# A change to a kernel

A Trainium2 kernel in Tile for eight cores. Each change is traced through the code before it is run; then its result is given, and at the end why.

## The inputs

From the reference program:

~~~python
kernel_name = 'mk_prb_d1_jaxref_r4_b32457'
~~~

The reference program's inputs, by name, type and shape, before any split over the cores:

~~~text
L0_attn_x: bfloat16 [4, 1024, 256]
L0_attn_Wq: bfloat16 [256, 256]
L0_attn_Wk: bfloat16 [256, 64]
L0_attn_Wv: bfloat16 [256, 64]
L0_attn_Wo: bfloat16 [256, 256]
L0_ffn_router_weight: bfloat16 [16, 256]
L0_ffn_router_bias: bfloat16 [16]
L0_ffn_w_gate: bfloat16 [16, 128, 256]
L0_ffn_w_up: bfloat16 [16, 128, 256]
L0_ffn_w_down: bfloat16 [16, 256, 128]
~~~

## The kernel

This version passes the check below.

~~~python
import concourse.bass as bass
import concourse.tile as tile
from concourse import mybir
from concourse.libnrt import (
    PhysicalAddress,
    get_dma_mask_from_physical,
    logical_to_physical_core_id,
)
BF = mybir.dt.bfloat16
F32 = mybir.dt.float32
ACTF = mybir.ActivationFunctionType
ALU = mybir.AluOpType
ENG = mybir.EngineType
AX = mybir.AxisListType
N_RANKS = 8
NJ = 4
NG = 4
NE = 16
def input_shard_spec():
    return {"L0_attn_x": (("core_a", "core_b"), "hbm", None)}
def _phys(arm, rank):
    first = arm.logical - arm.logical % N_RANKS
    return logical_to_physical_core_id(first + rank, arm.node_id_4 & 1, trn_type="TRN2")
def _send(tcc, arm, to_rank, sem, pairs):
    me, to = arm.pa.phys, _phys(arm, to_rank)
    mask = get_dma_mask_from_physical(me, to)
    pa = PhysicalAddress.from_phys(to)
    engines = [e for e in range(16) if mask >> e & 1]
    per = len(engines) // len(pairs)
    transfers = []
    for k, (src, dst) in enumerate(pairs):
        m = sum(1 << e for e in engines[k * per:(k + 1) * per])
        transfers.append(
            bass.RemoteDMATransfer(
                dma_engine_mask=m,
                srcs=[src],
                dsts=[bass.Dst(dst, rid=pa.rid, pnc=pa.pnc, write_sem=sem.sem)],
                alu_op=bass.HOSTGEN_ALU_COPY,
            )
        )
    tcc.remote_dma_fused(transfers)
def _n_engines(arm, frm, to):
    return bin(get_dma_mask_from_physical(_phys(arm, frm), _phys(arm, to))).count("1")
def kernel(tc, ins, outs):
    nc = tc.nc
    v, act, pe, pool, sp = nc.vector, nc.scalar, nc.tensor, nc.gpsimd, nc.sync
    out = outs[0]
    x_in = ins["L0_attn_x"]
    with (
        tc.sbuf_pool(name="const", bufs=1) as cp,
        tc.sbuf_pool(name="work", bufs=2) as wp,
        tc.sbuf_pool(name="prob", bufs=4) as prp,
        tc.psum_pool(name="ps_s", bufs=2) as ps_s,
        tc.psum_pool(name="ps_o", bufs=2) as ps_o,
        tc.psum_pool(name="ps_m", bufs=2) as ps_m,
        tc.tile_pool(name="dram", bufs=1, space=bass.MemoryType.DRAM) as dp,
    ):
        x_sb = cp.tile([128, NJ, 256], BF, name="x_sb")
        kvx = cp.tile([128, 2560], BF, name="kvx")
        kvo = cp.tile([128, 2560], BF, name="kvo")
        gath = cp.tile([128, NJ, N_RANKS, 256], BF, name="gath")
        for h in range(2):
            sp.dma_start(
                out=x_sb[64 * h:64 * h + 64],
                in_=x_in[0].rearrange("(p j) h -> p j h", j=NJ)[64 * h:64 * h + 64],
            )
        wk_sb = cp.tile([128, 2, 64], BF, name="wk_sb")
        wv_sb = cp.tile([128, 2, 64], BF, name="wv_sb")
        wq_sb = cp.tile([128, 2, 256], BF, name="wq_sb")
        act.dma_start(out=wk_sb[:], in_=ins["L0_attn_Wk"].rearrange("(c p) n -> p c n", p=128))
        act.dma_start(out=wq_sb[:], in_=ins["L0_attn_Wq"].rearrange("(c p) n -> p c n", p=128))
        act.dma_start(out=wv_sb[:], in_=ins["L0_attn_Wv"].rearrange("(c p) n -> p c n", p=128))
        rw_sb = cp.tile([NE, 256], BF, name="rw_sb")
        sp.dma_start(out=rw_sb[:], in_=ins["L0_ffn_router_weight"][:, :])
        bias_b = cp.tile([128, NE], BF, name="bias_b")
        sp.dma_start(out=bias_b[:], in_=ins["L0_ffn_router_bias"][:].partition_broadcast(128))
        wo_p = cp.tile([128, NG, 256], BF, name="wo_p")
        pool.memset(wo_p[:], 0.0)
        wg_n = cp.tile([128, NE, 256], BF, name="wg_n")
        wu_n = cp.tile([128, NE, 256], BF, name="wu_n")
        wd_n = cp.tile([128, NE, 2, 128], BF, name="wd_n")
        for q in range(4):
            es = slice(4 * q, 4 * q + 4)
            sp.dma_start(out=wg_n[:, es, :], in_=ins["L0_ffn_w_gate"][es].rearrange("e i h -> i e h"))
            sp.dma_start(out=wu_n[:, es, :], in_=ins["L0_ffn_w_up"][es].rearrange("e i h -> i e h"))
        for q in range(4):
            es = slice(4 * q, 4 * q + 4)
            for c in range(2):
                sp.dma_start(out=wd_n[:, es, c, :],
                             in_=ins["L0_ffn_w_down"][es, 128 * c:128 * c + 128, :].rearrange("e p i -> p e i"))
        wo_v = ins["L0_attn_Wo"].rearrange("(g h d) n -> h d g n", g=NG, h=4)
        for h in range(4):
            sp.dma_start(out=wo_p[32 * h:32 * h + 16, :, :], in_=wo_v[h])
        ident = cp.tile([128, 128], BF, name="ident")
        pool.memset(ident[:], 0.0)
        pool.affine_select(out=ident[:], in_=ident[:], compare_op=ALU.not_equal, fill=1.0,
                           base=0, pattern=[[-1, 128]], channel_multiplier=1)
        ones = cp.tile([128, 128], BF, name="ones")
        pool.memset(ones[:], 1.0)
        sel = cp.tile([128, 4], BF, name="sel")
        pool.memset(sel[:], 0.0)
        pool.affine_select(out=sel[:], in_=sel[:], compare_op=ALU.not_equal, fill=1.0,
                           base=-16, pattern=[[-32, 4]], channel_multiplier=1)
        wk_p = cp.tile([128, 2, NG, 4, 32], BF, name="wk_p")
        wq_p = cp.tile([128, 2, NG, 4, 32], BF, name="wq_p")
        pool.memset(wk_p[:], 0.0)
        pool.memset(wq_p[:], 0.0)
        v_own = kvo[:, 2048:].rearrange("p (j g d) -> p j g d", j=4, g=NG)
        pool.memset(kvo[:, 2048:], 1.0)
        for c in range(2):
            pool.tensor_copy(
                wk_p[:, c, :, :, 0:16],
                wk_sb[:, c, :].rearrange("p (g d) -> p g d", g=NG).unsqueeze(2).to_broadcast([128, NG, 4, 16]))
        for c in range(2):
            pool.tensor_copy(
                wq_p[:, c, :, :, 0:16].rearrange("p g h d -> p (g h) d"),
                wq_sb[:, c, :].rearrange("p (a d) -> p a d", d=16))
        st = cp.tile([128, NJ, 6], F32, name="st")
        mv = cp.tile([128, NJ, 2], F32, name="mv")
        for j in range(NJ):
            v.bn_stats(st[:, j, :], x_sb[:, j, :])
            v.bn_aggr(mv[:, j, :], st[:, j, :])
        std = cp.tile([128, NJ], F32, name="std")
        eps = cp.tile([128, 1], F32, name="eps")
        v.memset(eps[:], 1e-5)
        act.activation(std[:], mv[:, :, 1], ACTF.Sqrt, bias=eps[:, 0:1])
        rstd = cp.tile([128, NJ], F32, name="rstd")
        v.reciprocal(rstd[:], std[:])
        xn = cp.tile([128, NJ, 256], BF, name="xn")
        for j in range(NJ):
            v.tensor_scalar(xn[:, j, :], x_sb[:, j, :], mv[:, j, 0:1], rstd[:, j:j + 1],
                            op0=ALU.subtract, op1=ALU.mult)
        xnT = cp.tile([128, 2, 512], BF, name="xnT")
        pt = ps_m.tile([128, 2, 512], BF, name="pt", tag="m")
        for j in range(NJ):
            for c in range(2):
                pe.transpose(pt[:, c, 128 * j:128 * j + 128], xn[:, j, 128 * c:128 * c + 128], ident[:])
        v.tensor_copy(xnT[:, 0], pt[:, 0])
        act.copy(xnT[:, 1], pt[:, 1])
        qT = cp.tile([128, NG, 512], BF, name="qT")
        for g in range(NG):
            kp = ps_o.tile([128, 512], F32, name="kp", tag="o")
            for c in range(2):
                pe.matmul(kp[:], lhsT=wk_p[:, c, g].rearrange("p h d -> p (h d)"), rhs=xnT[:, c, :],
                          start=c == 0, stop=c == 1)
            act.copy(kvo[:, 512 * g:512 * g + 512], kp[:])
            qp = ps_m.tile([128, 512], F32, name="qp", tag="m")
            for c in range(2):
                pe.matmul(qp[:], lhsT=wq_p[:, c, g].rearrange("p h d -> p (h d)"), rhs=xnT[:, c, :],
                          start=c == 0, stop=c == 1)
            v.tensor_copy(qT[:, g, :], qp[:])
        vp = ps_o.tile([128, 4, 64], F32, name="vp", tag="o")
        for j in range(NJ):
            for c in range(2):
                pe.matmul(vp[:, j, :], lhsT=xnT[:, c, 128 * j:128 * j + 128], rhs=wv_sb[:, c, :],
                          start=c == 0, stop=c == 1)
        v.tensor_copy(v_own[:, :, :, 0:16], vp[:].rearrange("p j (g d) -> p j g d", g=NG))
        with tc.collective(replica_groups=[list(range(N_RANKS))], shared_outs=[kvx[:], gath[:]], sems=1 + NJ) as tcc:
            for arm in tc.SwitchCoreId([ENG.Pool], n=256):
                me = arm.logical % N_RANKS
                _send(tcc, arm, me ^ 1, tcc.sems[0],
                      [(kvo[:], kvx[:])])
            tcc.wait_inc(tcc.sems[0], 16, acquire=[kvx[:]])
            xT = cp.tile([128, 2, 512], BF, name="xT")
            rwT = cp.tile([128, 2, NE], BF, name="rwT")
            comb = cp.tile([128, NJ, NE], BF, name="comb")
            combT = cp.tile([NE, 512], BF, name="combT")
            cb = cp.tile([128, NE, 512], BF, name="cb")
            scr = dp.tile([NE, 512], BF, name="scr")
            def router_a():
                p1 = ps_m.tile([128, 2, 512], BF, name="p1", tag="m")
                for j in range(NJ):
                    for c in range(2):
                        pe.transpose(p1[:, c, 128 * j:128 * j + 128], x_sb[:, j, 128 * c:128 * c + 128], ident[:])
                v.tensor_copy(xT[:], p1[:])
                p2 = ps_m.tile([128, 2, NE], BF, name="p2", tag="m")
                for c in range(2):
                    pe.transpose(p2[:, c, :], rw_sb[:, 128 * c:128 * c + 128], ident[0:NE, 0:NE])
                v.tensor_copy(rwT[:], p2[:])
            def router_b():
                lp = ps_m.tile([128, NJ + 1, NE], F32, name="lp", tag="m")
                for j in range(NJ):
                    for c in range(2):
                        pe.matmul(lp[:, j, :], lhsT=xT[:, c, 128 * j:128 * j + 128], rhs=rwT[:, c, :],
                                  start=c == 0, stop=c == 1)
                for c in range(2):
                    pe.matmul(lp[:, NJ, :], lhsT=ones[:], rhs=rwT[:, c, :], start=c == 0, stop=c == 1)
                sh = [128, NJ, NE]
                cs = cp.tile([128, NE], F32, name="cs")
                v.tensor_copy(cs[:], lp[:, NJ, :])
                t1 = cp.tile(sh, F32, name="t1")
                v.tensor_tensor(t1[:], cs[:].unsqueeze(1).to_broadcast(sh), mv[:, :, 0:1].to_broadcast(sh), op=ALU.mult)
                t2 = cp.tile(sh, F32, name="t2")
                v.tensor_tensor(t2[:], lp[:, 0:NJ, :], t1[:], op=ALU.subtract)
                t3 = cp.tile(sh, F32, name="t3")
                v.tensor_tensor(t3[:], t2[:], rstd[:].unsqueeze(2).to_broadcast(sh), op=ALU.mult)
                th = cp.tile(sh, F32, name="th")
                act.activation(th[:], t3[:], ACTF.Tanh, scale=0.5)
                sc = cp.tile(sh, F32, name="sc")
                v.tensor_scalar(sc[:], th[:], 0.5, 0.5, op0=ALU.mult, op1=ALU.add)
                s = cp.tile(sh, F32, name="s")
                v.tensor_tensor(s[:], sc[:], bias_b[:].unsqueeze(1).to_broadcast(sh), op=ALU.add)
                s4 = s[:].rearrange("p j (g k) -> p (j g) k", k=4)
                pr = cp.tile([128, 16, 6], F32, name="pr")
                v.tensor_tensor(pr[:, :, 0:2], s4[:, :, 0:2], s4[:, :, 2:4], op=ALU.add)
                v.tensor_tensor(pr[:, :, 2:4], s4[:, :, 0:4:2], s4[:, :, 1:4:2], op=ALU.add)
                v.tensor_tensor(pr[:, :, 4:5], s4[:, :, 0:1], s4[:, :, 3:4], op=ALU.add)
                v.tensor_tensor(pr[:, :, 5:6], s4[:, :, 1:2], s4[:, :, 2:3], op=ALU.add)
                gs = cp.tile([128, NJ, 4], F32, name="gs")
                v.tensor_reduce(gs[:].rearrange("p j g -> p (j g)"), pr[:], axis=AX.X, op=ALU.max)
                sh4 = [128, NJ, 4, 4]
                other = gs[:].unsqueeze(2).to_broadcast(sh4)
                this = gs[:].unsqueeze(3).to_broadcast(sh4)
                c1 = cp.tile(sh4, F32, name="c1")
                v.tensor_tensor(c1[:], other, this, op=ALU.is_gt)
                c2 = cp.tile(sh4, F32, name="c2")
                v.tensor_tensor(c2[:], other, this, op=ALU.is_equal)
                v.tensor_tensor(c2[:], c2[:], tri[:].unsqueeze(1).to_broadcast(sh4), op=ALU.mult)
                v.tensor_tensor(c1[:], c1[:], c2[:], op=ALU.add)
                bt = cp.tile([128, NJ * 4], F32, name="bt")
                v.tensor_reduce(bt[:], c1[:].rearrange("p j g k -> p (j g) k"), axis=AX.X, op=ALU.add)
                gm = cp.tile([128, NJ * 4], F32, name="gm")
                v.tensor_scalar(gm[:], bt[:], 1.5, None, op0=ALU.is_lt)
                pen = cp.tile([128, NJ * 4], F32, name="pen")
                v.tensor_scalar(pen[:], gm[:], 1.0, 1e9, op0=ALU.subtract, op1=ALU.mult)
                mk = cp.tile([128, 16, 4], F32, name="mk")
                v.tensor_tensor(mk[:], s4, gm[:].unsqueeze(2).to_broadcast([128, 16, 4]), op=ALU.mult)
                v.tensor_tensor(mk[:], mk[:], pen[:].unsqueeze(2).to_broadcast([128, 16, 4]), op=ALU.add)
                mkj = mk[:].rearrange("p (j g) k -> p j (g k)", j=NJ)
                m8 = cp.tile([128, NJ, 8], F32, name="m8")
                rp = cp.tile([128, NJ, NE], F32, name="rp")
                for j in range(NJ):
                    v.max(m8[:, j, :], mkj[:, j, :])
                v.tensor_copy(m8[:, :, 4:8], m8[:, :, 0:1].to_broadcast([128, NJ, 4]))
                for j in range(NJ):
                    v.match_replace(rp[:, j, :], m8[:, j, :], mkj[:, j, :], -3e38)
                pk = cp.tile([128, NJ, NE], F32, name="pk")
                v.tensor_scalar(pk[:], rp[:], -1e38, None, op0=ALU.is_lt)
                ws = cp.tile([128, NJ, NE], F32, name="ws")
                v.tensor_tensor(ws[:], sc[:], pk[:], op=ALU.mult)
                wsum = cp.tile([128, NJ], F32, name="wsum")
                v.tensor_reduce(wsum[:], ws[:], axis=AX.X, op=ALU.add)
                v.tensor_scalar(wsum[:], wsum[:], 1e-20, 0.8, op0=ALU.add, op1=ALU.mult)
                wr = cp.tile([128, NJ], F32, name="wr")
                v.reciprocal(wr[:], wsum[:])
                v.tensor_tensor(comb[:], ws[:], wr[:].unsqueeze(2).to_broadcast(sh), op=ALU.mult)
            def router_c():
                p3 = ps_m.tile([NE, 512], BF, name="p3", tag="m")
                for j in range(NJ):
                    pe.transpose(p3[:, 128 * j:128 * j + 128], comb[:, j, :], ident[:])
                v.tensor_copy(combT[:], p3[:])
                sp.dma_start(out=scr[:], in_=combT[:])
                for q in range(4):
                    sp.dma_start(out=cb[:, 4 * q:4 * q + 4, :],
                                 in_=scr[4 * q:4 * q + 4, :].partition_broadcast(128))
            tri = cp.tile([128, 4, 4], F32, name="tri")
            pool.memset(tri[:], 1.0)
            pool.affine_select(out=tri[:], in_=tri[:], compare_op=ALU.is_gt, fill=0.0,
                               base=0, pattern=[[1, 4], [-1, 4]], channel_multiplier=0)
            wguT = cp.tile([128, NE, 4, 128], BF, name="wguT")
            wdT = cp.tile([128, NE, 2, 128], BF, name="wdT")
            def tr_gu(q):
                p = ps_m.tile([128, 2, 4, 128], BF, name="ptg", tag="m")
                for e2 in range(2):
                    e = 2 * q + e2
                    for c in range(2):
                        pe.transpose(p[:, e2, c, :], wg_n[:, e, 128 * c:128 * c + 128], ident[:])
                    for c in range(2):
                        pe.transpose(p[:, e2, 2 + c, :], wu_n[:, e, 128 * c:128 * c + 128], ident[:])
                v.tensor_copy(wguT[:, 2 * q:2 * q + 2], p[:])
            def tr_d(q):
                p = ps_m.tile([128, 4, 2, 128], BF, name="ptd", tag="m")
                for e4 in range(4):
                    for c in range(2):
                        pe.transpose(p[:, e4, c, :], wd_n[:, 4 * q + e4, c, :], ident[:])
                v.tensor_copy(wdT[:, 4 * q:4 * q + 4], p[:])
            hT = cp.tile([128, NE, 512], BF, name="hT")
            def expert(e):
                gp = ps_m.tile([128, 512], F32, name="gp", tag="m")
                for c in range(2):
                    pe.matmul(gp[:], lhsT=wguT[:, e, c, :], rhs=xnT[:, c, :], start=c == 0, stop=c == 1)
                th = wp.tile([128, 512], F32, name="thx")
                act.activation(th[:], gp[:], ACTF.Tanh, scale=0.5)
                up = ps_m.tile([128, 512], F32, name="up", tag="m")
                for c in range(2):
                    pe.matmul(up[:], lhsT=wguT[:, e, 2 + c, :], rhs=xnT[:, c, :], start=c == 0, stop=c == 1)
                a1 = wp.tile([128, 512], BF, name="a1")
                v.scalar_tensor_tensor(a1[:], th[:], 1.0, gp[:], op0=ALU.add, op1=ALU.mult)
                a2 = wp.tile([128, 512], BF, name="a2")
                v.tensor_tensor(a2[:], a1[:], up[:], op=ALU.mult)
                pool.tensor_tensor(hT[:, e, :], a2[:], cb[:, e, :], op=ALU.mult)
            on = cp.tile([128, NJ, NG, 128], BF, name="on")
            def post(j, ot):
                osb = wp.tile([128, NG, 128], BF, name="osb")
                v.tensor_copy(osb[:], ot[:])
                sm = ps_m.tile([128, 16], F32, name="sm", tag="m")
                for g in range(NG):
                    pe.matmul(sm[:, 4 * g:4 * g + 4], lhsT=osb[:, g, :], rhs=sel[:], start=True, stop=True)
                r = wp.tile([128, 16, 32], BF, name="r")
                rr = wp.tile([128, 16], F32, name="rr")
                v.reciprocal(rr[:], sm[:])
                v.tensor_copy(r[:], rr[:].unsqueeze(2).to_broadcast([128, 16, 32]))
                rb = ps_m.tile([128, NG, 128], F32, name="rb", tag="m")
                for g in range(NG):
                    pe.matmul(rb[:, g, :], lhsT=r[:, 4 * g:4 * g + 4, :].rearrange("p a b -> p (a b)"), rhs=ident[:],
                              start=True, stop=True)
                v.tensor_tensor(on[:, j], osb[:], rb[:], op=ALU.mult)
            def finish(j):
                y = ps_m.tile([128, 256], F32, name="y", tag="m")
                for e in range(NE):
                    pe.matmul(y[:], lhsT=hT[:, e, 128 * j:128 * j + 128], rhs=wdT[:, e].rearrange("p c i -> p (c i)"),
                              start=e == 0, stop=False)
                for g in range(NG):
                    pe.matmul(y[:], lhsT=on[:, j, g, :], rhs=wo_p[:, g, :], start=False, stop=g == NG - 1)
                ob = wp.tile([128, 256], BF, name="ob")
                v.tensor_tensor(ob[:], y[:], x_sb[:, j, :], op=ALU.add)
                for arm in tc.SwitchCoreId([ENG.Pool, ENG.SP], n=256):
                    me = arm.logical % N_RANKS
                    if me:
                        _send(tcc, arm, 0, tcc.sems[1 + j], [(ob[:], gath[:, j, me, :])])
                    else:
                        total = sum(_n_engines(arm, r, 0) for r in range(1, N_RANKS))
                        tcc.wait_inc(tcc.sems[1 + j], total, acquire=[gath[:, j]])
                        o_v = out.rearrange("b (s p j) h -> p (b s) j h", s=2, j=NJ)
                        sp.dma_start(out=o_v[:, 0, j, :], in_=ob[:])
                        sp.dma_start(out=o_v[:, 1:N_RANKS, j, :], in_=gath[:, j, 1:N_RANKS, :])
            tasks = {}
            def at(i, f, *a):
                tasks.setdefault(i, []).append((f, a))
            at(0, router_a)
            at(1, router_b)
            at(3, router_c)
            for q in range(8):
                at(4 + q, tr_gu, q)
            for q in range(4):
                at(12 + q, tr_d, q)
            for e in range(NE):
                at(14 + (e * 5) // 2, expert, e)
            for j in range(3):
                at(54 + 3 * j, finish, j)
            it = 0
            pend = None
            def av(pr_t, ot, j, s, g, hp):
                kv = kvo if s == 0 else kvx
                vv = kv[:, 2048:].rearrange("p (j g d) -> p j g d", j=4, g=NG)
                for c in range(4):
                    for h2 in range(2):
                        h = 2 * hp + h2
                        pe.matmul(ot[32 * h:32 * h + 32, g, :], lhsT=vv[:, c, g, :], rhs=pr_t[:, h2, c, :],
                                  start=(s == 0 and g == 0 and c == 0), stop=(s == 1 and g == NG - 1 and c == 3),
                                  skip_group_check=True)
            for j in range(NJ):
                ot = ps_o.tile([128, NG, 128], F32, name="ot", tag="o")
                for s in range(2):
                    for g in range(NG):
                        for hp in range(2):
                            kv = kvo if s == 0 else kvx
                            sc_t = ps_s.tile([128, 2, 4, 128], F32, name="sc_t", tag="s")
                            for c in range(4):
                                for h2 in range(2):
                                    h = 2 * hp + h2
                                    pe.matmul(sc_t[:, h2, c, :],
                                              lhsT=kv[32 * h:32 * h + 32, 512 * g + 128 * c:512 * g + 128 * c + 128],
                                              rhs=qT[32 * h:32 * h + 32, g, 128 * j:128 * j + 128],
                                              start=True, stop=True)
                            if pend is not None:
                                av(*pend)
                            pr_t = prp.tile([128, 2, 4, 128], BF, name="pr_t")
                            act.activation(pr_t[:].rearrange("p a b c -> p (a b c)"),
                                           sc_t[:].rearrange("p a b c -> p (a b c)"), ACTF.Exp, scale=0.25)
                            pend = (pr_t, ot, j, s, g, hp)
                            for f, a in tasks.get(it, []):
                                f(*a)
                            it += 1
                av(*pend)
                pend = None
                post(j, ot)
            finish(3)
~~~

## The check

Each version is built for the chip and then run in the instruction-level simulator with its race detector on. The run must end, and the outputs must be finite and agree with the reference within bounds. A version can fail by a data race, a semaphore race, a deadlock, NaN or inf, wrong values, a read of memory that it has not written, or a refusal by the build. The simulator fills memory that was never written with NaN and refuses most reads of bytes that still belong to an earlier tile. Tile gives a tile its slot at its first write; tiles of one tag take their slots in the order in which the code first writes them, while other ready work may be reordered; a deadlock over slots is found when the kernel is built.

## Change 1, to the kernel above

~~~diff
--- before.py
+++ after.py
@@ -47,35 +47,32 @@
     out = outs[0]
     x_in = ins["L0_attn_x"]
     with (
+        tc.manual_schedule(),
         tc.sbuf_pool(name="const", bufs=1) as cp,
         tc.sbuf_pool(name="work", bufs=2) as wp,
-        tc.sbuf_pool(name="prob", bufs=4) as prp,
-        tc.psum_pool(name="ps_s", bufs=2) as ps_s,
-        tc.psum_pool(name="ps_o", bufs=2) as ps_o,
-        tc.psum_pool(name="ps_m", bufs=2) as ps_m,
+        tc.sbuf_pool(name="prob", bufs=26) as prp,
+        tc.psum_pool(name="ps_s", bufs=3) as ps_s,
+        tc.psum_pool(name="ps_a", bufs=1) as ps_a,
+        tc.psum_pool(name="ps_b", bufs=1) as ps_b,
         tc.tile_pool(name="dram", bufs=1, space=bass.MemoryType.DRAM) as dp,
     ):
         x_sb = cp.tile([128, NJ, 256], BF, name="x_sb")
         kvx = cp.tile([128, 2560], BF, name="kvx")
         kvo = cp.tile([128, 2560], BF, name="kvo")
         gath = cp.tile([128, NJ, N_RANKS, 256], BF, name="gath")
-        for h in range(2):
-            sp.dma_start(
-                out=x_sb[64 * h:64 * h + 64],
-                in_=x_in[0].rearrange("(p j) h -> p j h", j=NJ)[64 * h:64 * h + 64],
-            )
+        x_v = x_in[0].rearrange("(p j) h -> p j h", j=NJ)
+        sp.dma_start(out=x_sb[:, 0:2], in_=x_v[:, 0:2])
+        act.dma_start(out=x_sb[:, 2:4], in_=x_v[:, 2:4])
         wk_sb = cp.tile([128, 2, 64], BF, name="wk_sb")
         wv_sb = cp.tile([128, 2, 64], BF, name="wv_sb")
         wq_sb = cp.tile([128, 2, 256], BF, name="wq_sb")
-        act.dma_start(out=wk_sb[:], in_=ins["L0_attn_Wk"].rearrange("(c p) n -> p c n", p=128))
+        sp.dma_start(out=wk_sb[:], in_=ins["L0_attn_Wk"].rearrange("(c p) n -> p c n", p=128))
         act.dma_start(out=wq_sb[:], in_=ins["L0_attn_Wq"].rearrange("(c p) n -> p c n", p=128))
-        act.dma_start(out=wv_sb[:], in_=ins["L0_attn_Wv"].rearrange("(c p) n -> p c n", p=128))
+        sp.dma_start(out=wv_sb[:], in_=ins["L0_attn_Wv"].rearrange("(c p) n -> p c n", p=128))
         rw_sb = cp.tile([NE, 256], BF, name="rw_sb")
         sp.dma_start(out=rw_sb[:], in_=ins["L0_ffn_router_weight"][:, :])
         bias_b = cp.tile([128, NE], BF, name="bias_b")
         sp.dma_start(out=bias_b[:], in_=ins["L0_ffn_router_bias"][:].partition_broadcast(128))
-        wo_p = cp.tile([128, NG, 256], BF, name="wo_p")
-        pool.memset(wo_p[:], 0.0)
         wg_n = cp.tile([128, NE, 256], BF, name="wg_n")
         wu_n = cp.tile([128, NE, 256], BF, name="wu_n")
         wd_n = cp.tile([128, NE, 2, 128], BF, name="wd_n")
@@ -88,79 +85,103 @@
             for c in range(2):
                 sp.dma_start(out=wd_n[:, es, c, :],
                              in_=ins["L0_ffn_w_down"][es, 128 * c:128 * c + 128, :].rearrange("e p i -> p e i"))
-        wo_v = ins["L0_attn_Wo"].rearrange("(g h d) n -> h d g n", g=NG, h=4)
-        for h in range(4):
-            sp.dma_start(out=wo_p[32 * h:32 * h + 16, :, :], in_=wo_v[h])
+        warm = cp.tile([128, 512], BF, name="warm")
+        v.memset(warm[:], 0.0)
+        tick = cp.tile([128, 1], F32, name="tick")
+        eps = cp.tile([128, 1], F32, name="eps")
+        v.memset(eps[:], 1e-5)
+        act.activation(tick[:], eps[:], ACTF.Sqrt)
+        wmp = ps_s.tile([128, 2, 512], F32, name="wmp", tag="s")
+        for i in range(12):
+            pe.matmul(wmp[:, i % 2, :], lhsT=warm[:, 0:128], rhs=warm[:], start=True, stop=True)
         ident = cp.tile([128, 128], BF, name="ident")
         pool.memset(ident[:], 0.0)
         pool.affine_select(out=ident[:], in_=ident[:], compare_op=ALU.not_equal, fill=1.0,
                            base=0, pattern=[[-1, 128]], channel_multiplier=1)
+        wk_p = cp.tile([128, 2, NG, 4, 32], BF, name="wk_p")
+        wq_p = cp.tile([128, 2, NG, 4, 32], BF, name="wq_p")
+        pool.memset(wk_p[:], 0.0)
+        pool.memset(wq_p[:], 0.0)
+        for g in range(NG):
+            pool.tensor_copy(
+                wk_p[:, :, g, :, 0:16],
+                wk_sb[:, :, 16 * g:16 * g + 16].unsqueeze(2).to_broadcast([128, 2, 4, 16]))
+            pool.tensor_copy(
+                wq_p[:, :, g, :, 0:16], wq_sb[:, :, 64 * g:64 * g + 64].rearrange("p c (h d) -> p c h d", d=16))
+            if g == 0:
+                st = cp.tile([128, NJ, 6], F32, name="st")
+                mv = cp.tile([128, NJ, 2], F32, name="mv")
+                std = cp.tile([128, NJ], F32, name="std")
+                rstd = cp.tile([128, NJ], F32, name="rstd")
+                xn = cp.tile([128, NJ, 256], BF, name="xn")
+                for jj in (0, 2):
+                    for j in (jj, jj + 1):
+                        v.bn_stats(st[:, j, :], x_sb[:, j, :])
+                    for j in (jj, jj + 1):
+                        v.bn_aggr(mv[:, j, :], st[:, j, :])
+                act.activation(std[:], mv[:, :, 1], ACTF.Sqrt, bias=eps[:, 0:1])
+                v.reciprocal(rstd[:], std[:])
+                act.activation(tick[:], eps[:], ACTF.Exp)
+                for j in range(NJ):
+                    (pool if j == 3 else v).tensor_scalar(
+                        xn[:, j, :], x_sb[:, j, :], mv[:, j, 0:1], rstd[:, j:j + 1],
+                        op0=ALU.subtract, op1=ALU.mult)
+        v_own = kvo[:, 2048:].rearrange("p (j g d) -> p j g d", j=4, g=NG)
+        pool.memset(kvo[:, 2048:], 1.0)
         ones = cp.tile([128, 128], BF, name="ones")
         pool.memset(ones[:], 1.0)
         sel = cp.tile([128, 4], BF, name="sel")
         pool.memset(sel[:], 0.0)
         pool.affine_select(out=sel[:], in_=sel[:], compare_op=ALU.not_equal, fill=1.0,
                            base=-16, pattern=[[-32, 4]], channel_multiplier=1)
-        wk_p = cp.tile([128, 2, NG, 4, 32], BF, name="wk_p")
-        wq_p = cp.tile([128, 2, NG, 4, 32], BF, name="wq_p")
-        pool.memset(wk_p[:], 0.0)
-        pool.memset(wq_p[:], 0.0)
-        v_own = kvo[:, 2048:].rearrange("p (j g d) -> p j g d", j=4, g=NG)
-        pool.memset(kvo[:, 2048:], 1.0)
-        for c in range(2):
-            pool.tensor_copy(
-                wk_p[:, c, :, :, 0:16],
-                wk_sb[:, c, :].rearrange("p (g d) -> p g d", g=NG).unsqueeze(2).to_broadcast([128, NG, 4, 16]))
-        for c in range(2):
-            pool.tensor_copy(
-                wq_p[:, c, :, :, 0:16].rearrange("p g h d -> p (g h) d"),
-                wq_sb[:, c, :].rearrange("p (a d) -> p a d", d=16))
-        st = cp.tile([128, NJ, 6], F32, name="st")
-        mv = cp.tile([128, NJ, 2], F32, name="mv")
-        for j in range(NJ):
-            v.bn_stats(st[:, j, :], x_sb[:, j, :])
-            v.bn_aggr(mv[:, j, :], st[:, j, :])
-        std = cp.tile([128, NJ], F32, name="std")
-        eps = cp.tile([128, 1], F32, name="eps")
-        v.memset(eps[:], 1e-5)
-        act.activation(std[:], mv[:, :, 1], ACTF.Sqrt, bias=eps[:, 0:1])
-        rstd = cp.tile([128, NJ], F32, name="rstd")
-        v.reciprocal(rstd[:], std[:])
-        xn = cp.tile([128, NJ, 256], BF, name="xn")
-        for j in range(NJ):
-            v.tensor_scalar(xn[:, j, :], x_sb[:, j, :], mv[:, j, 0:1], rstd[:, j:j + 1],
-                            op0=ALU.subtract, op1=ALU.mult)
+        tri = cp.tile([128, 4, 4], F32, name="tri")
+        pool.memset(tri[:], 1.0)
+        pool.affine_select(out=tri[:], in_=tri[:], compare_op=ALU.is_gt, fill=0.0,
+                           base=0, pattern=[[1, 4], [-1, 4]], channel_multiplier=0)
+        wo_p = cp.tile([128, NG, 256], BF, name="wo_p")
+        pool.memset(wo_p[:], 0.0)
+        wo_v = ins["L0_attn_Wo"].rearrange("(g h d) n -> h d g n", g=NG, h=4)
+        for h in range(4):
+            sp.dma_start(out=wo_p[32 * h:32 * h + 16, :, :], in_=wo_v[h])
         xnT = cp.tile([128, 2, 512], BF, name="xnT")
-        pt = ps_m.tile([128, 2, 512], BF, name="pt", tag="m")
+        pts = [ps.tile([128, 512], BF, name="pt", tag="m") for ps in (ps_a, ps_b)]
         for j in range(NJ):
             for c in range(2):
-                pe.transpose(pt[:, c, 128 * j:128 * j + 128], xn[:, j, 128 * c:128 * c + 128], ident[:])
-        v.tensor_copy(xnT[:, 0], pt[:, 0])
-        act.copy(xnT[:, 1], pt[:, 1])
+                pe.transpose(pts[c][:, 128 * j:128 * j + 128], xn[:, j, 128 * c:128 * c + 128], ident[:])
+        v.tensor_copy(xnT[:, 0], pts[0][:])
+        act.copy(xnT[:, 1], pts[1][:])
         qT = cp.tile([128, NG, 512], BF, name="qT")
-        for g in range(NG):
-            kp = ps_o.tile([128, 512], F32, name="kp", tag="o")
-            for c in range(2):
-                pe.matmul(kp[:], lhsT=wk_p[:, c, g].rearrange("p h d -> p (h d)"), rhs=xnT[:, c, :],
-                          start=c == 0, stop=c == 1)
-            act.copy(kvo[:, 512 * g:512 * g + 512], kp[:])
-            qp = ps_m.tile([128, 512], F32, name="qp", tag="m")
-            for c in range(2):
-                pe.matmul(qp[:], lhsT=wq_p[:, c, g].rearrange("p h d -> p (h d)"), rhs=xnT[:, c, :],
-                          start=c == 0, stop=c == 1)
-            v.tensor_copy(qT[:, g, :], qp[:])
-        vp = ps_o.tile([128, 4, 64], F32, name="vp", tag="o")
-        for j in range(NJ):
-            for c in range(2):
-                pe.matmul(vp[:, j, :], lhsT=xnT[:, c, 128 * j:128 * j + 128], rhs=wv_sb[:, c, :],
-                          start=c == 0, stop=c == 1)
-        v.tensor_copy(v_own[:, :, :, 0:16], vp[:].rearrange("p j (g d) -> p j g d", g=NG))
+        def project(g, kp, qp, eng_k):
+            for w_p, o in ((wk_p, kp), (wq_p, qp)):
+                for c in range(2):
+                    pe.matmul(o, lhsT=w_p[:, c, g].rearrange("p h d -> p (h d)"), rhs=xnT[:, c, :],
+                              start=c == 0, stop=c == 1)
+            if eng_k is act:
+                act.copy(kvo[:, 512 * g:512 * g + 512], kp)
+            else:
+                v.tensor_copy(kvo[:, 512 * g:512 * g + 512], kp)
+            v.tensor_copy(qT[:, g, :], qp)
+        def project_m(g, eng_k=None):
+            kp = ps_a.tile([128, 512], F32, name="kp", tag="m")
+            qp = ps_b.tile([128, 512], F32, name="qp", tag="m")
+            project(g, kp[:], qp[:], eng_k)
+        kq = ps_s.tile([128, 2, 512], F32, name="kq", tag="s")
+        project(0, kq[:, 0], kq[:, 1], act)
+        def project_v():
+            vp = ps_a.tile([128, 4, 64], F32, name="vp", tag="m")
+            for j in range(NJ):
+                for c in range(2):
+                    pe.matmul(vp[:, j, :], lhsT=xnT[:, c, 128 * j:128 * j + 128], rhs=wv_sb[:, c, :],
+                              start=c == 0, stop=c == 1)
+            v.tensor_copy(v_own[:, :, :, 0:16], vp[:].rearrange("p j (g d) -> p j g d", g=NG))
         with tc.collective(replica_groups=[list(range(N_RANKS))], shared_outs=[kvx[:], gath[:]], sems=1 + NJ) as tcc:
-            for arm in tc.SwitchCoreId([ENG.Pool], n=256):
-                me = arm.logical % N_RANKS
-                _send(tcc, arm, me ^ 1, tcc.sems[0],
-                      [(kvo[:], kvx[:])])
-            tcc.wait_inc(tcc.sems[0], 16, acquire=[kvx[:]])
+            def send_kv():
+                for arm in tc.SwitchCoreId([ENG.Pool], n=256):
+                    me = arm.logical % N_RANKS
+                    _send(tcc, arm, me ^ 1, tcc.sems[0],
+                          [(kvo[:], kvx[:])])
+            def recv_kv():
+                tcc.wait_inc(tcc.sems[0], 16, acquire=[kvx[:]])
             xT = cp.tile([128, 2, 512], BF, name="xT")
             rwT = cp.tile([128, 2, NE], BF, name="rwT")
             comb = cp.tile([128, NJ, NE], BF, name="comb")
@@ -168,17 +189,17 @@
             cb = cp.tile([128, NE, 512], BF, name="cb")
             scr = dp.tile([NE, 512], BF, name="scr")
             def router_a():
-                p1 = ps_m.tile([128, 2, 512], BF, name="p1", tag="m")
+                p1 = ps_a.tile([128, 2, 512], BF, name="p1", tag="m")
                 for j in range(NJ):
                     for c in range(2):
                         pe.transpose(p1[:, c, 128 * j:128 * j + 128], x_sb[:, j, 128 * c:128 * c + 128], ident[:])
                 v.tensor_copy(xT[:], p1[:])
-                p2 = ps_m.tile([128, 2, NE], BF, name="p2", tag="m")
+                p2 = ps_b.tile([128, 2, NE], BF, name="p2", tag="m")
                 for c in range(2):
                     pe.transpose(p2[:, c, :], rw_sb[:, 128 * c:128 * c + 128], ident[0:NE, 0:NE])
                 v.tensor_copy(rwT[:], p2[:])
             def router_b():
-                lp = ps_m.tile([128, NJ + 1, NE], F32, name="lp", tag="m")
+                lp = ps_b.tile([128, NJ + 1, NE], F32, name="lp", tag="m")
                 for j in range(NJ):
                     for c in range(2):
                         pe.matmul(lp[:, j, :], lhsT=xT[:, c, 128 * j:128 * j + 128], rhs=rwT[:, c, :],
@@ -245,7 +266,7 @@
                 v.reciprocal(wr[:], wsum[:])
                 v.tensor_tensor(comb[:], ws[:], wr[:].unsqueeze(2).to_broadcast(sh), op=ALU.mult)
             def router_c():
-                p3 = ps_m.tile([NE, 512], BF, name="p3", tag="m")
+                p3 = ps_b.tile([NE, 512], BF, name="p3", tag="m")
                 for j in range(NJ):
                     pe.transpose(p3[:, 128 * j:128 * j + 128], comb[:, j, :], ident[:])
                 v.tensor_copy(combT[:], p3[:])
@@ -253,14 +274,10 @@
                 for q in range(4):
                     sp.dma_start(out=cb[:, 4 * q:4 * q + 4, :],
                                  in_=scr[4 * q:4 * q + 4, :].partition_broadcast(128))
-            tri = cp.tile([128, 4, 4], F32, name="tri")
-            pool.memset(tri[:], 1.0)
-            pool.affine_select(out=tri[:], in_=tri[:], compare_op=ALU.is_gt, fill=0.0,
-                               base=0, pattern=[[1, 4], [-1, 4]], channel_multiplier=0)
             wguT = cp.tile([128, NE, 4, 128], BF, name="wguT")
             wdT = cp.tile([128, NE, 2, 128], BF, name="wdT")
-            def tr_gu(q):
-                p = ps_m.tile([128, 2, 4, 128], BF, name="ptg", tag="m")
+            def tr_gu(q, ps):
+                p = ps.tile([128, 2, 4, 128], BF, name="ptg", tag="m")
                 for e2 in range(2):
                     e = 2 * q + e2
                     for c in range(2):
@@ -268,52 +285,83 @@
                     for c in range(2):
                         pe.transpose(p[:, e2, 2 + c, :], wu_n[:, e, 128 * c:128 * c + 128], ident[:])
                 v.tensor_copy(wguT[:, 2 * q:2 * q + 2], p[:])
-            def tr_d(q):
-                p = ps_m.tile([128, 4, 2, 128], BF, name="ptd", tag="m")
+            def tr_d(q, ps):
+                p = ps.tile([128, 4, 2, 128], BF, name="ptd", tag="m")
                 for e4 in range(4):
                     for c in range(2):
                         pe.transpose(p[:, e4, c, :], wd_n[:, 4 * q + e4, c, :], ident[:])
                 v.tensor_copy(wdT[:, 4 * q:4 * q + 4], p[:])
             hT = cp.tile([128, NE, 512], BF, name="hT")
+            mid = []
             def expert(e):
-                gp = ps_m.tile([128, 512], F32, name="gp", tag="m")
+                gp = ps_a.tile([128, 512], F32, name="gp", tag="m")
                 for c in range(2):
                     pe.matmul(gp[:], lhsT=wguT[:, e, c, :], rhs=xnT[:, c, :], start=c == 0, stop=c == 1)
-                th = wp.tile([128, 512], F32, name="thx")
-                act.activation(th[:], gp[:], ACTF.Tanh, scale=0.5)
-                up = ps_m.tile([128, 512], F32, name="up", tag="m")
+                up = ps_b.tile([128, 512], F32, name="up", tag="m")
                 for c in range(2):
                     pe.matmul(up[:], lhsT=wguT[:, e, 2 + c, :], rhs=xnT[:, c, :], start=c == 0, stop=c == 1)
-                a1 = wp.tile([128, 512], BF, name="a1")
-                v.scalar_tensor_tensor(a1[:], th[:], 1.0, gp[:], op0=ALU.add, op1=ALU.mult)
-                a2 = wp.tile([128, 512], BF, name="a2")
-                v.tensor_tensor(a2[:], a1[:], up[:], op=ALU.mult)
-                pool.tensor_tensor(hT[:, e, :], a2[:], cb[:, e, :], op=ALU.mult)
+                uc = wp.tile([128, 512], BF, name="uc")
+                v.tensor_tensor(uc[:], up[:], cb[:, e, :], op=ALU.mult)
+                def rest():
+                    th = wp.tile([128, 512], F32, name="thx")
+                    act.activation(th[:], gp[:], ACTF.Tanh, scale=0.5)
+                    a1 = wp.tile([128, 512], BF, name="a1")
+                    v.scalar_tensor_tensor(a1[:], th[:], 1.0, gp[:], op0=ALU.add, op1=ALU.mult)
+                    pool.tensor_tensor(hT[:, e, :], a1[:], uc[:], op=ALU.mult)
+                mid.append(rest)
             on = cp.tile([128, NJ, NG, 128], BF, name="on")
-            def post(j, ot):
-                osb = wp.tile([128, NG, 128], BF, name="osb")
-                v.tensor_copy(osb[:], ot[:])
-                sm = ps_m.tile([128, 16], F32, name="sm", tag="m")
-                for g in range(NG):
-                    pe.matmul(sm[:, 4 * g:4 * g + 4], lhsT=osb[:, g, :], rhs=sel[:], start=True, stop=True)
-                r = wp.tile([128, 16, 32], BF, name="r")
-                rr = wp.tile([128, 16], F32, name="rr")
-                v.reciprocal(rr[:], sm[:])
-                v.tensor_copy(r[:], rr[:].unsqueeze(2).to_broadcast([128, 16, 32]))
-                rb = ps_m.tile([128, NG, 128], F32, name="rb", tag="m")
-                for g in range(NG):
-                    pe.matmul(rb[:, g, :], lhsT=r[:, 4 * g:4 * g + 4, :].rearrange("p a b -> p (a b)"), rhs=ident[:],
-                              start=True, stop=True)
-                v.tensor_tensor(on[:, j], osb[:], rb[:], op=ALU.mult)
-            def finish(j):
-                y = ps_m.tile([128, 256], F32, name="y", tag="m")
-                for e in range(NE):
-                    pe.matmul(y[:], lhsT=hT[:, e, 128 * j:128 * j + 128], rhs=wdT[:, e].rearrange("p c i -> p (c i)"),
-                              start=e == 0, stop=False)
-                for g in range(NG):
-                    pe.matmul(y[:], lhsT=on[:, j, g, :], rhs=wo_p[:, g, :], start=False, stop=g == NG - 1)
-                ob = wp.tile([128, 256], BF, name="ob")
-                v.tensor_tensor(ob[:], y[:], x_sb[:, j, :], op=ALU.add)
+            osb = cp.tile([128, NJ, NG, 128], BF, name="osb")
+            probs = {}
+            ots = {}
+            def av(j, g, sides=(0, 1)):
+                if sides[0] == 0:
+                    ots[j, g] = ps_b.tile([128, 128], F32, name="ot", tag="m")
+                ot = ots[j, g]
+                for s in sides:
+                    kv = kvo if s == 0 else kvx
+                    vv = kv[:, 2048:].rearrange("p (j g d) -> p j g d", j=4, g=NG)
+                    for c in range(4):
+                        for h in range(4):
+                            pe.matmul(ot[32 * h:32 * h + 32, :], lhsT=vv[:, c, g, :],
+                                      rhs=probs[j, s, g][h // 2][:, h % 2, c, :],
+                                      start=s == 0 and c == 0, stop=s == 1 and c == 3, skip_group_check=True)
+                if sides[-1] == 1:
+                    v.tensor_copy(osb[:, j, g, :], ot[:])
+            rrs = {}
+            def post_a(j, gs):
+                sm = ps_b.tile([128, 16], F32, name="sm", tag="m")
+                for g in gs:
+                    pe.matmul(sm[:, 4 * g:4 * g + 4], lhsT=osb[:, j, g, :], rhs=sel[:], start=True, stop=True)
+                rr = wp.tile([128, 16], BF, name="rr")
+                with nc.allow_low_precision("the normalizer is rounded as the probabilities are"):
+                    v.reciprocal(rr[:, 4 * gs[0]:4 * gs[-1] + 4], sm[:, 4 * gs[0]:4 * gs[-1] + 4])
+                rrs[j] = rr
+            def post_b(j, gs):
+                rr = rrs[j]
+                rb = ps_b.tile([128, NG, 128], F32, name="rb", tag="m")
+                for g in gs:
+                    for h in range(4):
+                        pe.matmul(rb[32 * h:32 * h + 32, g, :],
+                                  lhsT=rr[:, 4 * g + h:4 * g + h + 1].to_broadcast([128, 32]),
+                                  rhs=ident[:], start=True, stop=True)
+                sl = slice(gs[0], gs[-1] + 1)
+                v.tensor_tensor(on[:, j, sl], osb[:, j, sl], rb[:, sl], op=ALU.mult)
+            ys = {}
+            def y_ffn(j, lo, hi):
+                if lo == 0:
+                    ys[j] = ps_a.tile([128, 256], F32, name="y", tag="m")
+                for e in range(lo, hi):
+                    pe.matmul(ys[j][:], lhsT=hT[:, e, 128 * j:128 * j + 128],
+                              rhs=wdT[:, e].rearrange("p c i -> p (c i)"), start=e == 0, stop=False)
+            def y_attn(j, gs):
+                for g in gs:
+                    pe.matmul(ys[j][:], lhsT=on[:, j, g, :], rhs=wo_p[:, g, :], start=False, stop=g == NG - 1)
+                if gs[-1] == NG - 1:
+                    ob = wp.tile([128, 256], BF, name="ob")
+                    v.tensor_tensor(ob[:], ys[j][:], x_sb[:, j, :], op=ALU.add)
+                    ys[j] = ob
+            def emit(j):
+                ob = ys[j]
                 for arm in tc.SwitchCoreId([ENG.Pool, ENG.SP], n=256):
                     me = arm.logical % N_RANKS
                     if me:
@@ -324,55 +372,89 @@
                         o_v = out.rearrange("b (s p j) h -> p (b s) j h", s=2, j=NJ)
                         sp.dma_start(out=o_v[:, 0, j, :], in_=ob[:])
                         sp.dma_start(out=o_v[:, 1:N_RANKS, j, :], in_=gath[:, j, 1:N_RANKS, :])
+            pairs = [(0, 0, g) for g in range(NG)] + [(1, 0, g) for g in range(NG)]
+            pairs += [(0, 1, g) for g in range(NG)] + [(1, 1, g) for g in range(NG)]
+            pairs += [(j, s, g) for j in (2, 3) for g in range(NG) for s in range(2)]
+            def scores(i):
+                j, s, g = pairs[i]
+                kv = kvo if s == 0 else kvx
+                t = [ps_s.tile([128, 2, 4, 128], F32, name="sc_t", tag="s") for _ in range(2)]
+                for c in range(4):
+                    for h in range(4):
+                        pe.matmul(t[h // 2][:, h % 2, c, :],
+                                  lhsT=kv[32 * h:32 * h + 32, 512 * g + 128 * c:512 * g + 128 * c + 128],
+                                  rhs=qT[32 * h:32 * h + 32, g, 128 * j:128 * j + 128],
+                                  start=True, stop=True)
+                return t
             tasks = {}
             def at(i, f, *a):
                 tasks.setdefault(i, []).append((f, a))
-            at(0, router_a)
-            at(1, router_b)
-            at(3, router_c)
-            for q in range(8):
-                at(4 + q, tr_gu, q)
+            ALL = (0, 1, 2, 3)
+            at(-1, project_m, 1, act)
+            at(0, project_m, 2)
+            at(1, project_m, 3)
+            at(2, project_v)
+            at(2, send_kv)
+            at(2, router_a)
+            at(3, router_b)
             for q in range(4):
-                at(12 + q, tr_d, q)
-            for e in range(NE):
-                at(14 + (e * 5) // 2, expert, e)
-            for j in range(3):
-                at(54 + 3 * j, finish, j)
-            it = 0
-            pend = None
-            def av(pr_t, ot, j, s, g, hp):
-                kv = kvo if s == 0 else kvx
-                vv = kv[:, 2048:].rearrange("p (j g d) -> p j g d", j=4, g=NG)
-                for c in range(4):
-                    for h2 in range(2):
-                        h = 2 * hp + h2
-                        pe.matmul(ot[32 * h:32 * h + 32, g, :], lhsT=vv[:, c, g, :], rhs=pr_t[:, h2, c, :],
-                                  start=(s == 0 and g == 0 and c == 0), stop=(s == 1 and g == NG - 1 and c == 3),
-                                  skip_group_check=True)
-            for j in range(NJ):
-                ot = ps_o.tile([128, NG, 128], F32, name="ot", tag="o")
-                for s in range(2):
-                    for g in range(NG):
-                        for hp in range(2):
-                            kv = kvo if s == 0 else kvx
-                            sc_t = ps_s.tile([128, 2, 4, 128], F32, name="sc_t", tag="s")
-                            for c in range(4):
-                                for h2 in range(2):
-                                    h = 2 * hp + h2
-                                    pe.matmul(sc_t[:, h2, c, :],
-                                              lhsT=kv[32 * h:32 * h + 32, 512 * g + 128 * c:512 * g + 128 * c + 128],
-                                              rhs=qT[32 * h:32 * h + 32, g, 128 * j:128 * j + 128],
-                                              start=True, stop=True)
-                            if pend is not None:
-                                av(*pend)
-                            pr_t = prp.tile([128, 2, 4, 128], BF, name="pr_t")
-                            act.activation(pr_t[:].rearrange("p a b c -> p (a b c)"),
-                                           sc_t[:].rearrange("p a b c -> p (a b c)"), ACTF.Exp, scale=0.25)
-                            pend = (pr_t, ot, j, s, g, hp)
-                            for f, a in tasks.get(it, []):
-                                f(*a)
-                            it += 1
-                av(*pend)
-                pend = None
-                post(j, ot)
-            finish(3)
+                at(3 + q, tr_gu, 2 * q, ps_a)
+                at(3 + q, tr_gu, 2 * q + 1, ps_b)
+            at(5, router_c)
+            at(7, tr_d, 0, ps_a)
+            at(7, tr_d, 1, ps_b)
+            at(6, recv_kv)
+            at(8, tr_d, 2, ps_a)
+            at(8, tr_d, 3, ps_b)
+            for g in range(NG):
+                at(9 + g, av, 0, g)
+                at(13 + g, av, 1, g)
+                at(18 + 2 * g, av, 2, g)
+                if g < 3:
+                    at(26 + 2 * g, av, 3, g)
+            for e, i in enumerate([6, 7, 8, 9, 10, 11, 12, 13, 14, 15, 16, 17, 18, 19, 20, 21]):
+                at(i, expert, e)
+            at(14, post_a, 0, ALL)
+            at(15, post_b, 0, ALL)
+            at(17, post_a, 1, ALL)
+            at(18, post_b, 1, ALL)
+            for j in range(2):
+                at(22 + 2 * j, y_ffn, j, 0, 8)
+                at(23 + 2 * j, y_ffn, j, 8, 16)
+                at(23 + 2 * j, y_attn, j, ALL)
+                at(24 + 2 * j, emit, j)
+            at(25, post_a, 2, ALL)
+            at(26, post_b, 2, ALL)
+            at(27, y_ffn, 2, 0, 8)
+            at(28, y_ffn, 2, 8, 16)
+            at(28, y_attn, 2, ALL)
+            at(29, emit, 2)
+            at(29, y_ffn, 3, 0, 8)
+            at(30, y_ffn, 3, 8, 16)
+            at(31, post_a, 3, (0, 1, 2))
+            at(31, post_b, 3, (0, 1, 2))
+            at(31, y_attn, 3, (0, 1, 2))
+            at(31, av, 3, 3, (0,))
+            cur = scores(0)
+            for f, a in tasks.get(-1, []):
+                f(*a)
+            for i in range(32):
+                nxt = scores(i + 1) if i < 31 else None
+                probs[pairs[i]] = []
+                for k in range(2):
+                    p = prp.tile([128, 2, 4, 128], BF, name="pr_t")
+                    act.activation(p[:].rearrange("p a b c -> p (a b c)"),
+                                   cur[k][:].rearrange("p a b c -> p (a b c)"), ACTF.Exp, scale=0.25)
+                    probs[pairs[i]].append(p)
+                    if k == 0:
+                        for f in mid:
+                            f()
+                        mid.clear()
+                cur = nxt
+                for f, a in tasks.get(i, []):
+                    f(*a)
+            av(3, 3, (1,))
+            post_a(3, (3,))
+            post_b(3, (3,))
+            y_attn(3, (3,))
+            emit(3)
~~~

### Trace

1. Hunks in order.
 - Pools: `tc.manual_schedule()` is added. Tag "s" has 3 slots, `ps_a` and `ps_b` have one slot each, and `prob` goes from 4 to 26.
 - Loads: `x_sb` is split by j over SP and ACT; `wk`/`wv` move to SP.
 - Prologue: `warm`, `tick` and `wmp` are new; `wk_p`/`wq_p` are filled per g; `xn[:, 3]` moves to Pool; `tri`, `wo_p` and `eps` move.
 - Projections become `project`, `project_m` and `project_v`; `kq` is in tag "s". The kvx exchange becomes `send_kv` and `recv_kv`.
 - Router and transposes take `ps_a` or `ps_b`; `expert` defers its second half through `mid`.
 - `av` is per (j, g); `post` and `finish` split into `post_a`, `post_b`, `y_ffn`, `y_attn` and `emit`; new task table and main loop.

2. PSUM. `wmp`, `kq` and `sc_t` are 4 KiB, two banks each: 3 × 2 = 6. `ps_a` and `ps_b` tiles are at most 2 KiB (`ptg` is 2·4·128·2 = 2048), so 1 + 1. The total is 8 banks, exactly what the chip has.

3. SBUF in bytes per partition. Const through `bias_b`: 30752. Three expert weights: 24576. `warm` to `wq_p`: 5440. `st` to `xn`: 2240. `ones` to `qT`: 8544. `xT` to `cb`: 19648. Router temporaries: 3968. `wguT`, `wdT`, `hT`, `on`, `osb`: 49152. Const is 144320. Work is (1024 + 2048 + 1024 + 32 + 512) × 2 = 9280. Prob is 26 × 2048 = 53248. The sum is 206848, against about 208 KiB, so about 6,000 remain.

4. Are the prologue operands legal and written first? `wk_sb[:, :, 16g:16g+16]` broadcast is [128,2,4,16], matching `wk_p[:, :, g, :, 0:16]`. The wq column 64g+16h+d agrees with the old a = 4g+h. Pool's `tensor_scalar` uses SBUF and [128,1] F32 scalars. Pool waits there on `rstd`, which depends only on V, ACT and loads. `eps` is set before both `tick` activations. `tri` is written before `router_b` is called. The 1.0 fill of `kvo[:, 2048:]` precedes `project_v`. All closed.

5. Is a projection late? `scores(0)` follows `project(0,...)`. `scores(1)` at i=0 follows task -1, g=1; `scores(2)` at i=1 follows task 0, g=2; `scores(3)` at i=2 follows task 1, g=3. `project_v` precedes `send_kv` in task 2, so all 2560 columns of `kvo` are written before the send. `recv_kv` is task 6; the first kvx use is pair 8, issued by `scores(8)` at i=7. The wait still asks for 16 on `sems[0]` with one send to it, and the peer's send at task 2 needs no data from this core. Ordered.

6. Do row tiles collide in the scores? The four heads start at partitions 32h, so they are four row tiles. The Trainium skill's PSUM page says different row tiles must not write one bank at once. `t[h // 2][:, h % 2, c, :]` gives h=0..3 four separate banks, each 512 F32 wide. A slot passed to another head has an `Exp` read in between. `wmp` has no reader, but `scores(0)` waits on copies of a projection issued after it, and matmuls complete in program order. Closed.

7. Can tag "s" lock? At i=0, `cur` holds two slots. `scores(1)` writes its first tile to the third, and its second tile at c=0, h=2 waits for `Exp` of `cur[0]`, which is written later in the code. That `Exp` is on ACT and needs only `scores(0)`, already ahead on PE. What stands before it on ACT is `project_m(1, act)`'s copy, fed by PE work before `scores(1)`. At i=14, ACT runs `Exp` k=0, then the deferred Tanh of expert 7, whose `gp` precedes `scores(15)` on PE, then `Exp` k=1. No engine cycle appears. At i=31 `nxt` is None. How `manual_schedule` hands out slots across engines is not shown; a strict global order would refuse this, but per-engine order does not.

8. Prob slots. Pairs 0..9 are live before `av(0,0)` in task 9: 20 tiles. Each task 9..16 frees two pairs while one is added. The peak 20 is under 26. Readiness: `av(0,g)` at 9+g needs pair 8+g; `av(1,g)` at 13+g needs 12+g; `av(2,g)` at 18+2g needs 17+2g; `av(3,g)` at 26+2g needs 25+2g; `av(3,3,(0,))` at 31 needs pair 30. All are produced by then.

9. Single-slot tags. Does a later `ps_a` tile precede the release of `gp`? Expert e is the last `ps_a` user of its task; `mid` runs after the next `Exp` k=0, before that iteration's tasks. At 7, `tr_d(0, ps_a)` comes after `rest` of expert 0. Expert 15 is at 21, its `rest` at 22, and y of j=0 opens in task 22. y closes at 23, 25, 28, then y of j=3 opens at 29 with no other `ps_a` user. `up` is released by `uc` in the same task, so `sm` and `rb` follow cleanly. The `ot` left open at 31 is followed in `ps_b` only by `av(3,3,(1,))`, because that task lists `post_a`/`post_b` first. No cycle.

10. Accumulation flags. `ot` starts each quadrant 32h at s=0, c=0 and adds 7 more; zeroing is per bank and quadrant, so heads do not disturb each other. Column tiles may share a bank by the same skill page. `rb` is single-shot per (h, g); a later start clears bits, not data. y starts only at e=0, and nothing else writes its bank across tasks.

11. Normaliser. `sel` picks row 32h+16, a ones column; `sm` columns 4g+h hold denominators by token. `rr[:, 4g+h]` broadcast to 32 columns against `ident` puts 1/denominator[t] on rows 32h..32h+31, the old `r` product. The bf16 reciprocal is inside `allow_low_precision`. For gs=(3,), only `sm` and `rr` columns 12..15 are written and read. Every V instruction has at most one PSUM input: `lp` with `t1`, `up`×`cb`, `th` with `gp`, `osb`×`rb`, y with `x_sb`. Pool's product `a1`×`uc` is SBUF only. The factors equal the old ones, reordered.

12. Late tasks. `post_a(0)` at 14 follows `av(0,3)` at 12; `post_a(1)` at 17 follows 16; `post_a(2)` at 25 follows 24; `post_a(3,(0,1,2))` at 31 follows 30. `wguT` is complete in task 6 before expert 0; `wdT` by task 8. `cb` comes from `router_c` in task 5. `emit` keeps the old counts per `sems[1 + j]`; core 0 can block Pool and SP at 24 only after the last expert's Pool work at 22.

13. Weighing: the riskiest access is the fourth live score tile in three slots, closed by `act.activation(p[:]...cur[k][:]...)`, which depends on nothing behind the blocked matmul. Next is the kvx read at i=7, closed by `at(6, recv_kv)`. No fault was found in the printed lines; the remaining doubt is slot handling under manual order. The forecast is a pass.

Verdict before the run: it passes the check (chance of passing: 74 in 100).

### Result

The version passed the check.

## Why change 1 passed

A near version read memory that it had not written, or went out of bounds:

~~~text
concourse.bass_interp.WorkerFailure: Worker process crashed during simulation: 1 (exit code 1), 2 (exit code 1), 3 (exit code 1), 4 (exit code 1), 5 (exit code 1), 6 (exit code 1), 7 (exit code 1), 8 (exit code 1)
Worker 1 raised RuntimeError: Attempt to read data for sbuf tensor kvx_117 (id: 7) accessed memory that's uninitialized
(The other workers' errors are in this exception's `raised`, and on stderr.)
~~~

From that version to this one:

~~~diff
--- before.py
+++ after.py
@@ -404,5 +404,5 @@
             at(7, tr_d, 0, ps_a)
             at(7, tr_d, 1, ps_b)
-            at(7, recv_kv)
+            at(6, recv_kv)
             at(8, tr_d, 2, ps_a)
             at(8, tr_d, 3, ps_b)
~~~

`recv_kv` holds `tcc.wait_inc(tcc.sems[0], 16, acquire=[kvx[:]])`. By a settled fact about the tools, this executes nothing where it stands: it makes this core's later reads and writes of `kvx` wait for the count. Its place in the code therefore decides.

In trip i the loop first runs `nxt = scores(i + 1) if i < 31 else None`, and only then the tasks of i. Pairs 0 to 7 have s = 0 and read `kvo`. `pairs[8]` is (0, 1, 0), so `scores(8)`, the first reader of `kvx`, is written at the top of trip 7. `at(6, recv_kv)` puts the declaration in the tasks of trip 6, one step before that read, and the score matmuls wait for the peer's 16.

The near version has `at(7, recv_kv)`. There the declaration follows `scores(8)` in trip 7, so that read is bound to no count. Its run names the buffer, "sbuf tensor kvx_117", and calls it uninitialized. The message names no instruction; the reader is likely the matmul with `lhsT=kv[32 * h:32 * h + 32, ...]` of pair 8.

The send side holds as well: `send_kv` is the task of trip 2, after `project_m` for g = 1, 2, 3 and after `project_v`, so all 2560 columns of `kvo` are written first.

On a chip. No chip run of this version is shown, and a pass in the simulator leaves that open.

The trace in hindsight. The forecast was right. Step 5 decided it: `scores(8)` at i=7 against `recv_kv` at task 6. Step 13 ranks that read only second.

Step 9 is false in "followed in `ps_b` only by `av(3,3,(1,))`": `post_a(3, (3,))` and `post_b(3, (3,))` open `ps_b` tiles afterwards, once `ot` has been copied to `osb`.

Step 12 is false in "core 0 can block Pool": `wait_inc` holds no engine, and what waits is SP's DMA reading `gath`.

Step 7 left open how `manual_schedule` hands out slots. The pass settles that three score slots with two tiles per pair do not lock.

To carry over. When a one-trip lookahead issues reads ahead of a task table, check that each `wait_inc(..., acquire=...)` stands in the code before the first looked-ahead read of its buffer, not merely in the same trip.
